# A change to a kernel

A Trainium2 kernel in raw Bass. Each change is traced through the code before it is run; then its result is given, and at the end why.

## The inputs

The reference program's inputs, by name, type and shape:

~~~text
L0_attn_x: float32 [16, 512, 256]
L0_attn_Wq: float32 [256, 256]
L0_attn_bq: float32 [256]
L0_attn_Wk: float32 [256, 256]
L0_attn_bk: float32 [256]
L0_attn_Wv: float32 [256, 256]
L0_attn_bv: float32 [256]
L0_attn_gamma: float32 [256]
L0_attn_beta: float32 [256]
L0_ffn_router_w: float32 [8, 256]
L0_ffn_experts_bias: float32 [8]
L0_ffn_w1: float32 [8, 256, 512]
L0_ffn_w3: float32 [8, 256, 512]
L0_ffn_w2: float32 [8, 512, 256]
L0_ffn_sw1: float32 [1, 256, 512]
L0_ffn_sw3: float32 [1, 256, 512]
L0_ffn_sw2: float32 [1, 512, 256]
~~~

## The kernel

This version passes the check below. Parts that the changes do not touch are left out, as marked.

~~~python
from contextlib import ExitStack
import concourse.bass as bass
from concourse import mybir
ALU = mybir.AluOpType
ACT = mybir.ActivationFunctionType
AX_X = mybir.AxisListType.X
F32 = mybir.dt.float32
R32 = mybir.dt.float32r
BF16 = mybir.dt.bfloat16
U32 = mybir.dt.uint32
I32 = mybir.dt.int32
P = 128
# ... lines 13 to 19 stand in the diff
def chain(engine, sem, per_batch):
    at = [0, 0]
    def begin(batch):
        at[:] = [batch, 0]
    def mark(ins):
        at[1] += 1
        ins.then_inc(sem, 1)
    def link(ins):
        mark(ins)
        engine.wait_ge(sem, at[0] * per_batch + at[1])
    def end():
        assert at[1] == per_batch, tuple(at)
    return begin, mark, link, end
def attention_phase(nc, t, part_dram, xn_dram, rows_dram, top, place):
    B, S, C = t["x"].shape
    H = 16
    D = C // H
    NT = S // P
    NC = C // P
    HT = H // NC
    E = t["rw"].shape[0]
    NPAIR = len(PART_PAIRS)
    ROW_MASK = NPAIR * D
    ROWS_S = ROW_MASK + 1
# ... lines 44 to 52 stand in the diff
        def ps(name, shape, dt=F32):
            return ctx.enter_context(nc.psum_tensor(name, shape, dt))
# ... lines 55 to 60 stand in the diff
        zeros = sb("zeros", [P, rows_dram.shape[2] * C // P])
        lg, top8, place8 = sb("lg", [P, NT, E]), sb("top8", [P, NT, 8]), sb("place8", [P, NT, 8], U32)
        gamma_b, beta_b, bv_b = sb("gamma_b", [P, C]), sb("beta_b", [P, C]), sb("bv_b", [P, C])
        rbias_b = sb("rbias_b", [P, E])
        one = sb("one", [1, 1])
        bcol = sb("bcol", [P, 2 * NC])
        wqk = [sb(f"wqk_{s}", [P, NC, 2 * NC, P], R32) for s in "hl"]
        wv = [sb(f"wv_{s}", [P, NC, C + E], R32) for s in "hl"]
        x_sb, xn = sb("x_sb", [P, NT, C]), sb("xn", [P, NT, C])
        ln_a, ln_q, ln_t = sb("ln_a", [P, NT, C]), sb("ln_q", [P, NT, C]), sb("ln_t", [P, NT, C])
        lanes = sb("lanes", [P, NT, 16])
        brow, browp = ln_q[0:1, 0:2].rearrange("p t c -> p (t c)"), ln_q[0:1, 2:4].rearrange("p t c -> p (t c)")
        rw_sb = ln_t[0:E, 0]
        tree1, tree2, tree3 = sb("tree1", [P, NT, 8]), sb("tree2", [P, NT, 4]), sb("tree3", [P, NT, 2])
# ... lines 75 to 92 stand in the diff
        y = sb("y", [P, NT, C])
        junk, vs = sb("junk", [P, NT, C], BF16), sb("vs", [P, NT])
        sm2 = sb("sm2", [P, 9, NT])
        s_ps = [ps(f"s_ps{i}", [P, S]) for i in range(2)]
        st_ps = [ps(f"st_ps{i}", [P, S]) for i in range(2)]
        misc = [ps(f"misc{i}", [P, 512]) for i in range(2)]
# ... lines 99 to 111 stand in the diff
        qk_written, aug_loaded, nm_ready, neg_ps, neg_out, neg_stored, neg_loaded = (
            [sem(f"{n}{i}") for i in range(2)] for n in (
                "qk_written", "aug_loaded", "nm_ready", "neg_ps", "neg_out", "neg_stored", "neg_loaded"))
        AUG_DMAS = 2 * NPAIR + 2
        s_units = []
        for half_ in range(2):
            for q in reversed(range(NT)):
                keys = P * (q + 1)
                heads = S // keys
                s_units += [(q, h, heads, keys) for h in range(HH * half_, HH * (half_ + 1), heads)]
        st_units = []
        for g in range(GROUPS):
            for j in range(NT):
                heads = S // (S - P * j)
                st_units += [(g, j, h, heads) for h in range(0, GH, heads)]
        NU = len(s_units)
        NU2 = NU // 2
        assert len(st_units) == NU and NU % 4 == 0
        first_unit = {(g, j): min(u for u, v in enumerate(st_units) if v[:2] == (g, j))
                      for g in range(GROUPS) for j in range(NT)}
        last_unit = {(g, j): max(u for u, v in enumerate(st_units) if v[:2] == (g, j))
# ... lines 133 to 142 left out
        AT_RELU = 4
        AT_OUT_SQUARE = 12
        AT_SQUARE = 9
# ... lines 146 to 152 stand in the diff
        K_BANK, V_BANK, O_BANK = (1, 0, 0, 1), (0, 1, 1, 0), (0, 0, 1, 0)
# ... lines 154 to 159 stand in the diff
            def static(i):
                body(i, i % 2, 1 <= i <= B, 0 <= i < B, 0 <= i + 1 < B, 0 <= i + 2 < B, 0 <= i + 3 < B)
            for i in range(-3, 2):
# ... lines 163 to 170 left out
        def _(sp):
            wst = qf[:].rearrange("p a (c n) -> p a c n", c=NC)
# ... lines 173 to 178 left out
            for dst, src in ((gamma_b, t["gamma"]), (beta_b, t["beta"]), (bv_b, t["bv"]), (rbias_b, t["rb"])):
                sp.dma_start(dst[:], src.rearrange("(a n) -> a n", a=1).to_broadcast([P, src.shape[0]])
# ... lines 181 to 184 left out
            def store_norm(b):
                await_(sp, xn_ready, b + 1)
                sp.dma_start(xn_dram[b].rearrange("(t p) c -> p t c", p=P), xn[:]).then_inc(xn_stored, 16)
                for k in range(2):
                    sp.dma_start(rows_dram[b, k].rearrange("(p r) c -> p (r c)", p=P), zeros[:]).then_inc(cleared, 16)
            def store_parts(b, tt):
                if tt == 0:
# ... lines 192 to 221 stand in the diff
                    await_(sp, qk_written[1], 16 * 2 * (i + 2))
                    load_aug(i + 1, 1 - par, 1)
                if attend:
                    load_neg(i, par, 1)
                if project:
# ... lines 227 to 230 left out
                if project:
                    store_parts(i + 2, 0)
                    await_(sp, qk_written[0], 16 * 2 * (i + 3))
# ... lines 234 to 237 left out
                if attend:
# ... lines 239 to 242 left out
                if project:
                    if attend:
                        await_(sp, st_scored, NU * i + NU2)
                    load_aug(i + 2, par, 0)
                    store_parts(i + 2, 1)
                if maxima:
# ... lines 249 to 254 left out
        def _(pool):
            gp = nc.gpsimd
            gp.memset(identf[:], 1.0).then_inc(consts, 1)
# ... lines 258 to 300 stand in the diff
                    await_(pool, res_in, 32 * i)
                    for q in range(NT):
                        gp.tensor_tensor(res[:, q], res[:, q], beta_b[:], ALU.add).then_inc(res_ready, 1)
# ... lines 304 to 330 stand in the diff
        @block.scalar
        def _(act):
            fn = nc.scalar.activation
            def exps(b, u):
                g, j, h, heads = st_units[u]
                w = S - P * j
                await_(act, st_scored, NU * b + u + 1)
                if u == first_unit[g, j]:
                    await_(act, pv_done, NPV * b + NT * g + j - 1)
                fn(pT[:, j % 2, h:h + heads, 0:w], unit_view(st_ps[u % 2], heads, w), ACT.Exp).then_inc(exp_done, 1)
# ... lines 341 to 344 left out
            def copy_neg(b, tt):
                await_(act, neg_ps[tt], b + 1)
                await_(act, neg_stored[tt], 16 * b)
                fn(negT[:, tt], misc[1][0:2 * HH, 0:S // 2].bitcast(BF16), ACT.Copy).then_inc(neg_out[tt], 1)
            def x_high(b, c):
                await_(act, xt_ps, NC * b + c + 1)
                fn(xhl[:, 0, c], misc[1 - c][:], ACT.Copy).then_inc(xh_done, 1)
            def tile_out(b, k):
# ... lines 353 to 359 stand in the diff
                fn(qf[:, u], misc[K_BANK[k]][:], ACT.Relu, bias=bcol[:, u:u + 1], scale=scale).then_inc(qf_ready, 1)
            await_(act, bcol_ok, 1)
            def body(i, par, tail, attend, maxima, project, norm):
                for s in range(NU):
                    if attend:
# ... lines 365 to 367 left out
                    if s == AT_NEG_OUT[1] and attend:
                        copy_neg(i, 1)
                    if s == AT_RELU and maxima:
                        await_(act, v_out, NT * (i + 2))
                        await_(act, pv_done, NPV * i)
                        fn(v_aug[1 - par][:, :, :, 0:D], vtmp[:].rearrange("p t (h d) -> p t h d", h=H),
                           ACT.Relu).then_inc(vaug_done, 1)
                    if s in AT_X and project:
                        x_high(i + 2, AT_X.index(s))
                    if s in AT_K and project:
                        tile_out(i + 2, AT_K.index(s))
# ... lines 379 to 383 left out
                    if s == AT_COPY[0] and attend:
                        copy_out(i, 0)
                    if s == AT_MASK and project:
                        await_(act, mk_ps, i + 3)
                        await_(act, mk_stored, 16 * (i + 2))
                        fn(mkT[:], misc[1][0:2 * NT, 0:P // 2].bitcast(BF16), ACT.Copy).then_inc(mk_out, 1)
                    if s == AT_COPY[1] and attend:
                        copy_out(i, 1)
                    if s == AT_NEG_OUT[0] and maxima:
                        copy_neg(i + 1, 0)
                    if s == AT_SQUARE and norm:
                        await_(act, a_ready, i + 4)
                        fn(ln_t[:], ln_a[:], ACT.Square).then_inc(sq_done, 1)
                    if s == AT_COPY[2] and attend:
# ... lines 398 to 400 left out
        def _(dve):
            vec = nc.vector
            _, setup_mark, setup, _ = chain(dve, setup_sem, 0)
            vec.memset(v_aug[0][:, :, :, D + 1:32], 0.0)
            vec.memset(v_aug[1][:, :, :, D + 1:32], 0.0)
# ... lines 406 to 413 stand in the diff
            for a in range(2):
                for c in range(NC):
                    src = wst[:, a, c].rearrange("p (t h d) -> p t d h", t=NC, h=HT)
                    hi, lo = (w[:, c, NC * a:NC * (a + 1)].rearrange("p t (d h) -> p t d h", h=HT) for w in wqk)
                    for tt in range(NC):
                        setup(vec.tensor_copy(hi[:, tt], src[:, tt]))
                        setup_mark(vec.tensor_tensor(lo[:, tt], src[:, tt], hi[:, tt].bitcast(F32), ALU.subtract))
            setup(vec.tensor_copy(wv[0][:, :, 0:C], wst[:, 2]))
            setup(vec.tensor_tensor(wv[1][:, :, 0:C], wst[:, 2], wv[0][:, :, 0:C].bitcast(F32), ALU.subtract))
# ... lines 423 to 430 left out
            vec.tensor_tensor(wv[1][:, :, C:C + E], rwp, wv[0][:, :, C:C + E].bitcast(F32), ALU.subtract
                              ).then_inc(rw_cut, 1)
            await_(dve, bcol_ps, 1)
            vec.tensor_scalar(bcol[:, 0:NC], misc[1][:, 0:NC], float(D) ** -0.5, None, ALU.mult)
# ... lines 435 to 464 left out
            def ln_var_fold(b):
                fold4(lanes[:, :, 0:4], lanes[:, :, 4:8], sm[:, SUM], ln)
                vec.tensor_scalar(sm[:, V1], sm[:, SUM], 1.0 / C, LN1_EPS, ALU.mult, ALU.add).then_inc(v1_ready, 1)
# ... lines 468 to 476 left out
            def ln_root_end(b):
# ... lines 478 to 480 left out
                ln(vec.tensor_tensor(s[REM], s[SH], s[SL], ALU.mult))
                ln(vec.scalar_tensor_tensor(s[T3], s[REM], -2.0, s[T2], ALU.mult, ALU.add))
                ln(vec.tensor_tensor(s[T2], s[SL], s[SL], ALU.mult))
                ln(vec.tensor_tensor(s[REM], s[T3], s[T2], ALU.subtract))
                ln(vec.tensor_tensor(s[T3], s[REM], s[R1], ALU.mult))
                ln(vec.scalar_tensor_tensor(s[ROOT], s[T3], 0.5, s[D1], ALU.mult, ALU.add))
                ln_mark(vec.reciprocal(s[RD], s[ROOT]))
                ln(vec.tensor_scalar(s[DH].bitcast(U32), s[ROOT].bitcast(U32), HIGH_BITS, None, ALU.bitwise_and))
                ln_mark(vec.tensor_tensor(s[DL], s[ROOT], s[DH], ALU.subtract))
                ln(vec.tensor_scalar(s[NRD], s[RD], -1.0, None, ALU.mult))
            def ln_quotient(b):
                for i in range(NT):
                    last = vec.tensor_scalar(ln_q[:, i], ln_a[:, i], sm[:, RD, i:i + 1], None, ALU.mult)
                ln(last)
            def ln_quotient_bits(b):
                vec.tensor_scalar(ln_q[:].bitcast(U32), ln_q[:].bitcast(U32), HIGH_BITS, None, ALU.bitwise_and
                                  ).then_inc(q_ready, 1)
            def ln_masks(b):
                await_(dve, normed, b + 1)
                ln(vec.tensor_reduce(lanes[:], xn[:].rearrange("p t (k l) -> p t l k", l=16), AX_X, ALU.add))
            def ln_masks_end(b):
                fold(lanes[:], sm[:, SUM], ln)
                ln(vec.tensor_scalar(msk[:], sm[:, SUM], 0.0, None, ALU.not_equal))
                await_(dve, mk_ps, b)
                ln_mark(vec.tensor_scalar(mq[:, b], msk[:], 1.0, None, ALU.mult))
                ln_mark(vec.tensor_scalar(mk[:, 0], msk[:], 1.0, None, ALU.mult))
                vec.tensor_scalar(mk[:, 1], msk[:], 1.0, -MASKED, ALU.subtract, ALU.mult).then_inc(xn_ready, 1)
            def x_low(b, c):
# ... lines 509 to 518 stand in the diff
                    await_(dve, vaug_done, b)
                    await_(dve, top_chain, 3 * b)
                bank = misc[V_BANK[q]]
                vec.tensor_tensor(vtmp[:, q], bank[:, 0:C], bv_b[:], ALU.add)
                vec.tensor_tensor(lg[:, q], bank[:, C:C + E], rbias_b[:], ALU.add).then_inc(v_out, 1)
            def find_top(b):
                dve.wait_ge(v_out, NT * (b + 1))
# ... lines 526 to 528 left out
                last.then_inc(top_chain, 1)
                dve.wait_ge(top_chain, 3 * b + 1)
                vec.tensor_scalar(top[:, b], top8[:, :, 0:2], 1.0, None, ALU.mult)
                for i in range(NT):
                    last = vec.max_index(place8[:, i], top8[:, i], lg[:, i])
                last.then_inc(top_chain, 1)
                dve.wait_ge(top_chain, 3 * b + 2)
                vec.tensor_scalar(place[:, b], place8[:, :, 0:2], 1.0, None, ALU.mult).then_inc(top_chain, 1)
            def row_maximum(b, u):
                q, h, heads, keys = s_units[u]
                await_(dve, s_scored, NU * b + u + 1)
                vec.tensor_reduce(mx[:, q, h:h + heads], unit_view(s_ps[u % 2], heads, keys), AX_X, ALU.max
                                  ).then_inc(s_max, 2)
            def minus_maxima(b, tt):
                m = mx[:, :, HH * tt:HH * (tt + 1)]
                await_(dve, s_max, 2 * NU * b + 2 * NU2 * (tt + 1))
                await_(dve, neg_ps[tt], b)
                neg(vec.tensor_scalar(nm[:, tt, :, 0], m, -1.0, None, ALU.mult))
                vec.scalar_tensor_tensor(nm[:, tt, :, 1], m, -1.0, nm[:, tt, :, 0], ALU.mult, ALU.subtract
                                         ).then_inc(nm_ready[tt], 1)
            def normalise(b, g):
# ... lines 550 to 552 left out
                vec.reciprocal(rsum[:], om[:, :, :, D]).then_inc(chain_norm, 1)
                await_(dve, chain_norm, 2 * (GROUPS * b + g) + 1)
                vec.tensor_tensor(rsum[:], rsum[:], mq[:, b].rearrange("p (t o) -> p t o", o=1).to_broadcast(
                    [P, NT, GH]), ALU.mult).then_inc(chain_norm, 1)
                await_(dve, chain_norm, 2 * (GROUPS * b + g) + 2)
                yg = y[:, :, GH * D * g:GH * D * (g + 1)].rearrange("p t (h d) -> p t h d", h=GH)
                vec.tensor_tensor(yg, om[:, :, :, 0:D], rsum[:].rearrange("p t (h o) -> p t h o", o=1).to_broadcast(
                    [P, NT, GH, D]), ALU.mult).then_inc(o_normed, 1)
# ... lines 561 to 570 left out
            def out_variance(b):
                await_(dve, vs_done, b + 1)
                vec.tensor_scalar(s2[2], vs[:], 1.0 / C, LN2_EPS, ALU.mult, ALU.add).then_inc(v2_ready, 1)
            def out_scale(b):
# ... lines 575 to 577 left out
                out(vec.tensor_tensor(s2[6], s2[5], s2[3], ALU.add))
                out(vec.tensor_scalar(s2[7], s2[6], 0.5, None, ALU.mult))
                out(vec.reciprocal(s2[8], s2[7]))
                out_end()
            def out_gamma(b):
                for i in range(NT):
                    last = vec.scalar_tensor_tensor(y[:, i], y[:, i], sm2[:, 8, i:i + 1], gamma_b[:], ALU.mult, ALU.mult)
                last.then_inc(y_scaled, 1)
            def body(i, par, tail, attend, maxima, project, norm):
                for s in range(NU):
                    if maxima:
# ... lines 589 to 601 left out
                            out_scale(i - 1)
                        if s == AT_OUT[4]:
                            out_gamma(i - 1)
# ... lines 605 to 612 stand in the diff
                            find_top(i + 2)
                    if maxima and s in (NU2 - 1, NU - 1):
                        minus_maxima(i + 1, s // NU2)
                    if attend:
# ... lines 617 to 651 left out
        def _(pe):
            mm, tp = nc.tensor.matmul, nc.tensor.transpose
# ... lines 654 to 659 left out
            for u in range(2 * NC):
                last = mm(misc[1][:, u:u + 1], browp[0:1, P * u:P * (u + 1)], one[:], start=True, stop=True)
# ... lines 662 to 664 left out
            def three(out, lhs, rhs, first, last):
                for n, (a, c) in enumerate(((0, 0), (0, 1), (1, 0))):
                    ins = mm(out, lhs[a], rhs[c], start=first and n == 0, stop=last and n == 2)
                return ins
            def transposes(b, c):
                for i in range(NT):
                    last = tp(misc[1 - c][:, P * i:P * (i + 1)], xn[:, i, P * c:P * (c + 1)], identf[:])
                last.then_inc(xt_ps, 1)
            def project_tile(b, k):
                u = TILE_ORDER[k]
# ... lines 675 to 677 left out
                last.then_inc(qk_ps, 1)
            def values(b, q):
                for c in range(NC):
                    last = three(misc[V_BANK[q]][:, 0:C + E], [xhl[:, a, c, P * q:P * (q + 1)] for a in range(2)],
                                 [w[:, c] for w in wv], c == 0, c == NC - 1)
                last.then_inc(v_ps, 1)
# ... lines 684 to 718 stand in the diff
                await_(pe, exp_done, NU * b + last_unit[g, j] + 1)
                if j == 0:
                    await_(pe, ot_copied, GROUPS * b + g - 1)
                for n in range(GH):
                    last = mm(oT[g % 2][32 * n:32 * (n + 1), P * j:S], v_aug[par][:, j, GH * g + n],
# ... lines 724 to 731 left out
            def body(i, par, tail, attend, maxima, project, norm):
                for s in range(NU):
                    b = i + 2
                    if s == AT_NEG[1] and attend:
                        if tail:
                            await_(pe, o_normed, GROUPS * i - 1)
                        else:
                            await_(pe, v_out, NT * (i + 2) - 1)
                        maxima_rows(i, 1)
                    if s == AT_ROWS[3] and tail:
                        await_(pe, v_out, NT * (min(i + 2, B) if isinstance(i, int) else i + 2))
                        await_(pe, o_normed, GROUPS * i - 2)
                        output_rows(i - 1, 3)
                    if project:
                        if s == AT_X[0]:
                            await_(pe, xn_ready, b + 1)
                            await_(pe, neg_out[1], i + 1)
                            await_(pe, v_out, NT * b)
# ... lines 750 to 758 left out
                        if s == AT_MASK:
                            await_(pe, qf_ready, 2 * NC * b + 1)
                            mask_rows(b)
                        if s == AT_K[2]:
                            await_(pe, qf_ready, 2 * NC * b + 2)
                            project_tile(b, 2)
                        if s == AT_K[3]:
                            await_(pe, mk_out, b + 1)
                            project_tile(b, 3)
                    if s == AT_ROWS[0] and attend:
                        if project:
                            await_(pe, qf_ready, 2 * NC * b + 3)
                        await_(pe, o_normed, GROUPS * i)
                        output_rows(i, 0)
                    if s == AT_NEG[0] and maxima:
                        if project:
                            await_(pe, qf_ready, 2 * NC * b + 4)
                        await_(pe, neg_out[1], i + 1)
                        maxima_rows(i + 1, 0)
                    if project:
                        if s == AT_V[0]:
                            await_(pe, qf_ready, 2 * NC * b + 3)
                            await_(pe, o_normed, GROUPS * i + 1)
                            values(b, 0)
                        if s == AT_V[1]:
                            await_(pe, qf_ready, 2 * NC * b + 4)
                            await_(pe, neg_out[0], i + 2)
                            values(b, 1)
                    if s == AT_ROWS[1] and attend:
                        if project:
                            await_(pe, v_out, NT * b + 1)
                        await_(pe, o_normed, GROUPS * i + 1)
                        output_rows(i, 1)
                    if project:
                        if s == AT_V[2]:
                            await_(pe, v_out, NT * b + 2)
                            values(b, 2)
                        if s == AT_V[3]:
                            await_(pe, v_out, NT * b + 1)
                            await_(pe, o_normed, GROUPS * i + 2)
                            values(b, 3)
                    if s == AT_ROWS[2] and attend:
                        if project:
                            await_(pe, v_out, NT * b + 3)
                        if maxima:
# ... lines 804 to 815 stand in the diff
                                    weigh(i, par, g, j)
            iterations(pe, body)
def routed_chunks(tokens, experts, size):
    return (2 * tokens + experts * (size - 1)) // size
def ffn_phase(nc, t, part_dram, xn_dram, rows_dram, top, place, out):
    B, S, C = t["x"].shape
    E, _, HID = t["w1"].shape
    NT, NC, NH = S // P, C // P, HID // P
    TILES = B * NT
    CHUNKS = routed_chunks(B * S, E, S)
    HALF = B // 2
# ... lines 827 to 829 left out
    results_dram = nc.dram_tensor("expert_results", (CHUNKS * S, C), F32, kind="Internal").ap()
    row_list = rows_dram.rearrange("b k r c -> (b k r) c")
    with ExitStack() as ctx:
        def sb(name, shape, dt=F32):
            return ctx.enter_context(nc.sbuf_tensor(name, shape, dt))
# ... lines 835 to 840 left out
        w_up = [[sb(f"w_up_{s}{i}", [P, 2, NC, HID], R32) for s in "hl"] for i in range(2)]
        w_dn = [[sb(f"w_dn_{s}{i}", [P, NH, C], R32) for s in "hl"] for i in range(2)]
# ... lines 843 to 847 left out
        rows = sb("rows", [P, 4, NT, C])
# ... lines 849 to 854 left out
        both, ranks = (yo[:].rearrange("p (a t) c -> p a (t c)", a=2)[:, a].rearrange("p (t e) -> p t e", e=E)
                       for a in range(2))
# ... lines 857 to 1010 left out
        def _(pool):
            gp = nc.gpsimd
            gp.memset(ident[:], 1.0).then_inc(consts, 1)
            gp.memset(tri[:], 1.0).then_inc(consts, 1)
            gp.iota(chunk_at_i[:], pattern=[[S, CHUNKS]], base=0, channel_multiplier=0).then_inc(consts, 1)
            for k in range(E):
                gp.memset(iota[:, k:k + 1], float(k)).then_inc(consts, 1)
            pool.wait_ge(consts, 3 + E)
            gp.affine_select(out=ident[:], in_=ident[:], compare_op=ALU.is_equal, fill=0.0, base=0,
                             pattern=[[-1, P]], channel_multiplier=1).then_inc(consts, 1)
            gp.affine_select(out=tri[:], in_=tri[:], compare_op=ALU.is_ge, fill=0.0, base=-1,
                             pattern=[[1, P]], channel_multiplier=-1).then_inc(consts, 1)
            def cut_low(k, par):
                for q in range(PIECES):
                    high, low, raw = piece(q, par)
                    pool.wait_ge(w_high, k * PIECES + (q + 1))
                    gp.tensor_tensor(low, raw, high.bitcast(F32), ALU.subtract).then_inc(w_low, 1)
            def scatter(b):
                pool.wait_ge(rows_in[b % 4], 16 * (b // 4 + 1))
                for k in range(2):
                    for i in range(NT):
                        at = slot[:, k, NT * b + i:NT * b + i + 1]
                        gp.indirect_dma_start(row_list, bass.IndirectOffsetOnAxis(ap=at, axis=0), rows[:, b % 4, i],
                                              None).then_inc(scattered[b % 4], 16)
            def gather(c):
                if c >= 3:
                    pool.wait_ge(final_done, c - 2)
                for k in range(2):
                    for i in range(NT):
                        at = slot[:, k, NT * c + i:NT * c + i + 1]
# ... lines 1041 to 1099 left out
        def _(dve):
# ... lines 1101 to 1103 left out
            wide = [P, TILES, E]
            vec.memset(ones[:], 1.0)
            vec.tensor_tensor(gate[:, 0], tops[:, :, 1], tops[:, :, 0], ALU.subtract).then_inc(diff_ready, 1)
            dve.wait_ge(consts, N_CONSTS)
# ... lines 1108 to 1111 left out
            vec.tensor_tensor(bothb[:], pick[:, 0], pick[:, 1], ALU.add).then_inc(both_ready, 1)
# ... lines 1113 to 1152 left out
            def tile(n, par, m):
# ... lines 1154 to 1156 left out
                vec.tensor_tensor(hf[:, m % 2], sil[:, m % 2], gu[m % 2][:, 1], ALU.mult).then_inc(h_done, 1)
# ... lines 1158 to 1165 left out
            def add_shared(n, c, par):
                dve.wait_ge(y_ready, n + 1)
                dve.wait_ge(acc_in[par], 8 * (c - par) + 16)
                at = acc[:, c] if not known(c) else acc[:, c % HALF]
                vec.tensor_tensor(at, yp[:], at, ALU.add).then_inc(y_out, 1)
# ... lines 1171 to 1193 left out
            def complete(c, k, results):
# ... lines 1195 to 1199 left out
                for i in range(NT):
                    at = acc[:, c % HALF, i]
# ... lines 1202 to 1228 left out
        def _(pe):
            mm, tp = nc.tensor.matmul, nc.tensor.transpose
# ... lines 1231 to 1285 left out
            pe.wait_ge(consts, N_CONSTS)
# ... lines 1287 to 1292 left out
def program(nc, t, out):
    B, S, C = t["x"].shape
    E, NT = t["rw"].shape[0], S // P
# ... lines 1296 to 1321 left out
~~~

## The check

Each version is built for the chip and then run in the instruction-level simulator with its race detector on. The run must end, and the outputs must be finite and agree with the reference within bounds. A version can fail by a data race, a semaphore race, a deadlock, NaN or inf, wrong values, a read of memory that it has not written, or a refusal by the build. The simulator fills memory that was never written with NaN and refuses most reads of bytes that still belong to an earlier tile.

## Change 1, to the kernel above

~~~diff
--- before.py
+++ after.py
@@ -13,7 +13,8 @@
 HIGH_BITS = 0xFFFFF000
 MASKED = -float(2**32)
 LN1_EPS, LN2_EPS = 1e-5, 1e-8
-PART_PAIRS = [(0, 0), (1, 0), (0, 1), (1, 1), (0, 2), (2, 0)]
+PART_PAIRS = [(0, 0), (1, 0), (0, 1)]
+HALF_ROWS = 64
 def await_(engine, sem, count):
     if not isinstance(count, int) or count > 0:
         engine.wait_ge(sem, count)
@@ -44,9 +45,9 @@
     ROWS_ST = ROWS_S + 2
     GROUPS, GH = H // 4, 4
     HH = H // 2
-    part_scr = nc.dram_tensor("part_scr", (2, 3, NC, P, S), BF16, kind="Internal").ap()
-    mask_scr = nc.dram_tensor("mask_scr", (2, S), BF16, kind="Internal").ap()
-    neg_scr = nc.dram_tensor("neg_scr", (2, 2 * HH, S), BF16, kind="Internal").ap()
+    part_scr = nc.dram_tensor("part_scr", (2, 2, NC, P, S), F32, kind="Internal").ap()
+    mask_scr = nc.dram_tensor("mask_scr", (2, S), F32, kind="Internal").ap()
+    neg_scr = nc.dram_tensor("neg_scr", (2, 2 * HH, S), F32, kind="Internal").ap()
     with ExitStack() as ctx:
         def sb(name, shape, dt=F32):
             return ctx.enter_context(nc.sbuf_tensor(name, shape, dt))
@@ -55,6 +56,7 @@
         def sem(name):
             return ctx.enter_context(nc.semaphore(name))
         identf, identb = sb("identf", [P, P]), sb("identb", [P, P], BF16)
+        pickf, pick_rows = sb("pickf", [P, 2, P]), sb("pick_rows", [P, 2, P], BF16)
         cmaskf = sb("cmaskf", [P, 2, P])
         cmask = sb("cmask", [P, 2, P], BF16)
         half = sb("half", [P, NT])
@@ -75,18 +77,18 @@
         sm = sb("sm", [P, 20, NT])
         msk, mq = sb("msk", [P, NT]), sb("mq", [P, B, NT])
         mk = sb("mk", [P, 2, NT], BF16)
-        mkT = sb("mkT", [2 * NT, P], BF16)
+        mkT = sb("mkT", [2 * NT, P], R32)
         res, osum = sb("res", [P, NT, C]), sb("osum", [P, NT, C])
         xhl = sb("xhl", [P, 2, NC, S], R32)
-        qf, r1 = sb("qf", [P, 2 * NC, S]), sb("r1", [P, 2 * NC, S])
-        parts = sb("parts", [P, 3, 2 * NC, S], BF16)
+        qf, product = sb("qf", [P, 2 * NC, S]), sb("product", [P, NT, C])
+        parts = sb("parts", [P, 2, 2 * NC, S], R32)
         vtmp = sb("vtmp", [P, NT, C])
-        q_aug = [sb(f"q_aug{i}", [P, H, S], BF16) for i in range(2)]
-        k_aug = [sb(f"k_aug{i}", [P, H, S], BF16) for i in range(2)]
+        q_aug = [sb(f"q_aug{i}", [P, HH, S], R32) for i in range(2)]
+        k_aug = [sb(f"k_aug{i}", [P, HH, S], R32) for i in range(2)]
         v_aug = [sb(f"v_aug{i}", [P, NT, H, 32]) for i in range(2)]
         mx = sb("mx", [P, NT, H])
         nm = sb("nm", [P, 2, NT, 2, HH], BF16)
-        negT = sb("negT", [2 * HH, 2, S], BF16)
+        negT = sb("negT", [2 * HH, 2, S], R32)
         pT = sb("pT", [P, 2, GH, S])
         oTs = sb("oTs", [P, 2, S])
         rsum = sb("rsum", [P, NT, GH])
@@ -99,13 +101,13 @@
         oT = [ps(f"oT{i}", [P, 512]) for i in range(2)]
         (w_in, rows_in, consts, consts_dve, w_cut, rw_ps, rw_cut, setup_sem, bcol_ps, bcol_ok, pads, x_in,
          a_ready, sq_done, v1_ready, s1_ready, xn_ready, xt_ps, xh_done, xl_done, xn_stored, cleared,
-         top_chain, qk_ps, qf_ready, r1_done, b1_done, b2_done, v_ps, v_out, vaug_done, mk_ps, mk_out,
+         top_chain, qk_ps, qf_ready, low_done, v_ps, v_out, vaug_done, mk_ps, mk_out,
          mk_stored, s_scored, s_max, st_scored, exp_done, pv_done, ot_copied, o_ps, o_normed, res_in,
          res_ready, osum_ready, a2_ready, vs_done, v2_ready, s2_ready, y_scaled, y_done, y_stored, chain_ln,
          chain_neg, chain_out, chain_norm, chain_quot, q_ready, normed) = [sem(n) for n in (
              "w_in rows_in consts consts_dve w_cut rw_ps rw_cut setup_sem bcol_ps bcol_ok pads x_in a_ready "
              "sq_done v1_ready s1_ready xn_ready xt_ps xh_done xl_done xn_stored cleared top_chain qk_ps "
-             "qf_ready r1_done b1_done b2_done v_ps v_out vaug_done mk_ps mk_out mk_stored s_scored s_max "
+             "qf_ready low_done v_ps v_out vaug_done mk_ps mk_out mk_stored s_scored s_max "
              "st_scored exp_done pv_done ot_copied o_ps o_normed res_in res_ready osum_ready a2_ready vs_done "
              "v2_ready s2_ready y_scaled y_done y_stored chain_ln chain_neg chain_out chain_norm chain_quot "
              "q_ready normed").split()]
@@ -146,7 +148,6 @@
         AT_NORMALISE = (23, 29, 40, 5)
         AT_OUT = (9, 10, 13, 15, 16)
         AT_X_LOW = (5, 8)
-        AT_SECOND = (11, 13, 17, 23)
         AT_V_OUT = (26, 28, 31, 33)
         AT_TOP = 38
         AT_NORM = (1, 2, 3, 14, 15, 18, 20, 24, 26, 41, 42)
@@ -154,6 +155,9 @@
         S0, V1, R0, Q1, T1, D1, R1, SH, SL, REM, T2, T3, ROOT, RD, NRD, DH, DL, SUM, MEAN = (
             2, 1, 0, 3, 4, 5, 6, 7, 8, 9, 10, 11, 12, 13, 14, 15, 16, 17, 18)
         TILE_ORDER = [t_ + NC * w for t_ in range(NC) for w in range(2)]
+        def rows_of(par, tt, rows):
+            first = HALF_ROWS * ((tt + par) % 2)
+            return slice(first, first + rows)
         def unit_view(bank, heads, width):
             return bank[:, 0:heads * width].rearrange("p (h k) -> p h k", h=heads)
         def iterations(engine, body):
@@ -192,30 +196,31 @@
                     for k in range(2):
                         await_(sp, aug_loaded[k], 16 * AUG_DMAS * b)
                 for w in range(2):
-                    await_(sp, b2_done, 2 * NC * b + 2 * tt + w + 1)
+                    await_(sp, low_done, 2 * NC * b + 2 * tt + w + 1)
                     sp.dma_start(part_scr[w, :, tt].rearrange("a r n -> r a n"),
-                                 parts[:, :, tt + NC * w, :]).then_inc(qk_written[tt], 16)
+                                 parts[:, :, tt + NC * w, :].bitcast(F32)).then_inc(qk_written[tt], 16)
             def store_masks(b):
                 await_(sp, mk_out, b + 1)
-                sp.dma_start(mask_scr.rearrange("w (t p) -> (w t) p", p=P), mkT[:]).then_inc(mk_stored, 16)
+                sp.dma_start(mask_scr.rearrange("w (t p) -> (w t) p", p=P), mkT[:].bitcast(F32)).then_inc(mk_stored, 16)
             def load_aug(b, par, tt):
-                heads = slice(HH * tt, HH * (tt + 1))
+                first = rows_of(par, tt, 0).start
                 for n, (qp, kp) in enumerate(PART_PAIRS):
                     for w, part, dst in ((0, qp, q_aug[par]), (1, kp, k_aug[par])):
-                        sp.dma_start(dst[n * D:(n + 1) * D, heads].rearrange("d h n -> d (h n)"),
+                        sp.dma_start(dst[first + n * D:first + (n + 1) * D].rearrange("d h n -> d (h n)").bitcast(F32),
                                      part_scr[w, part, tt].rearrange("(d h) n -> d (h n)", h=HT)
                                      ).then_inc(aug_loaded[tt], 16)
                 await_(sp, mk_stored, 16 * (b + 1))
                 for w, dst in ((0, q_aug[par]), (1, k_aug[par])):
-                    sp.dma_start(dst[ROW_MASK:ROW_MASK + 1, heads], mask_scr[w:w + 1].rearrange(
+                    sp.dma_start(dst[first + ROW_MASK:first + ROW_MASK + 1].bitcast(F32), mask_scr[w:w + 1].rearrange(
                         "p (o n) -> p o n", o=1).to_broadcast([1, HH, S])).then_inc(aug_loaded[tt], 16)
             def load_neg(b, par, tt):
                 await_(sp, neg_out[tt], b + 1)
-                sp.dma_start(neg_scr[tt], negT[:, tt]).then_inc(neg_stored[tt], 16)
+                sp.dma_start(neg_scr[tt], negT[:, tt].bitcast(F32)).then_inc(neg_stored[tt], 16)
                 await_(sp, neg_stored[tt], 16 * (b + 1))
-                sp.dma_start(q_aug[par][ROWS_S:ROWS_ST, HH * tt:HH * (tt + 1)].rearrange("a h n -> a (h n)"),
+                first = rows_of(par, tt, 0).start
+                sp.dma_start(q_aug[par][first + ROWS_S:first + ROWS_ST].rearrange("a h n -> a (h n)").bitcast(F32),
                              neg_scr[tt].rearrange("(a h) n -> a (h n)", a=2)).then_inc(neg_loaded[tt], 16)
-            await_(sp, pads, 2)
+            await_(sp, pads, 4)
             def body(i, par, tail, attend, maxima, project, norm):
                 if maxima:
                     await_(sp, st_scored, NU * i)
@@ -258,43 +263,47 @@
             gp.memset(cmaskf[:], 0.0).then_inc(consts, 1)
             gp.memset(half[:], 0.5).then_inc(consts, 1)
             gp.memset(one[:], 1.0).then_inc(consts, 1)
-            await_(pool, consts, 4)
+            gp.memset(pickf[:], 1.0).then_inc(consts, 1)
+            await_(pool, consts, 5)
             gp.affine_select(out=identf[:], in_=identf[:], compare_op=ALU.is_equal, fill=0.0, base=0,
                              pattern=[[-1, P]], channel_multiplier=1).then_inc(consts, 1)
-            gp.affine_select(out=cmaskf[:, 0], in_=cmaskf[:, 0], compare_op=ALU.is_ge, fill=MASKED, base=0,
-                             pattern=[[-1, P]], channel_multiplier=1).then_inc(consts, 1)
-            gp.affine_select(out=cmaskf[:, 1], in_=cmaskf[:, 1], compare_op=ALU.is_ge, fill=MASKED, base=0,
-                             pattern=[[1, P]], channel_multiplier=-1).then_inc(consts, 1)
-            await_(pool, consts, 7)
+            for hh in range(2):
+                await_(pool, consts, 6 + 4 * hh)
+                at = slice(HALF_ROWS * hh, HALF_ROWS * (hh + 1))
+                for a in range(2):
+                    gp.affine_select(out=pickf[at, a], in_=pickf[at, a], compare_op=ALU.is_equal, fill=0.0,
+                                     base=HALF_ROWS * a, pattern=[[-1, P]], channel_multiplier=1
+                                     ).then_inc(consts, 1)
+                gp.affine_select(out=cmaskf[at, 0], in_=cmaskf[at, 0], compare_op=ALU.is_ge, fill=MASKED, base=0,
+                                 pattern=[[-1, P]], channel_multiplier=1).then_inc(consts, 1)
+                gp.affine_select(out=cmaskf[at, 1], in_=cmaskf[at, 1], compare_op=ALU.is_ge, fill=MASKED,
+                                 base=-HALF_ROWS, pattern=[[1, P]], channel_multiplier=-1).then_inc(consts, 1)
+            await_(pool, consts, 14)
             for k in range(2):
-                gp.memset(k_aug[k][ROW_MASK:P], 1.0).then_inc(pads, 1)
-                await_(pool, pads, k + 1)
-            def second(b, k):
+                for hh in range(2):
+                    gp.memset(k_aug[k][HALF_ROWS * hh + 32:HALF_ROWS * (hh + 1)].bitcast(F32), 1.0).then_inc(pads, 1)
+                    await_(pool, pads, 2 * k + hh + 1)
+            def low(b, k):
                 u = TILE_ORDER[k]
                 await_(pool, qf_ready, 2 * NC * b + k + 1)
-                gp.tensor_tensor(r1[:, u], qf[:, u], parts[:, 0, u], ALU.subtract).then_inc(r1_done, 1)
-            def third(b, k):
-                u = TILE_ORDER[k]
-                await_(pool, b1_done, 2 * NC * b + k + 1)
-                gp.tensor_tensor(parts[:, 2, u], r1[:, u], parts[:, 1, u], ALU.subtract).then_inc(b2_done, 1)
+                gp.tensor_tensor(parts[:, 1, u], qf[:, u], parts[:, 0, u].bitcast(F32), ALU.subtract
+                                 ).then_inc(low_done, 1)
             quot_begin, _, quot, quot_end = chain(pool, chain_quot, 5)
             def quotient(b):
                 quot_begin(b)
                 wide = [P, NT, C]
                 high_root, low_root, minus_reciprocal = (
                     sm[:, k].rearrange("p (t o) -> p t o", o=1).to_broadcast(wide) for k in (DH, DL, NRD))
-                product = r1[:, 0:2].rearrange("p a (t c) -> p (a t) c", c=C)
                 await_(pool, q_ready, b + 1)
-                await_(pool, b1_done, 2 * NC * b)
                 quot(gp.tensor_tensor(ln_t[:], ln_q[:], high_root, ALU.mult))
                 quot(gp.tensor_tensor(ln_t[:], ln_t[:], ln_a[:], ALU.subtract))
-                quot(gp.tensor_tensor(product, ln_q[:], low_root, ALU.mult))
-                quot(gp.tensor_tensor(ln_t[:], ln_t[:], product, ALU.add))
-                quot(gp.tensor_tensor(product, ln_t[:], minus_reciprocal, ALU.mult))
+                quot(gp.tensor_tensor(product[:], ln_q[:], low_root, ALU.mult))
+                quot(gp.tensor_tensor(ln_t[:], ln_t[:], product[:], ALU.add))
+                quot(gp.tensor_tensor(product[:], ln_t[:], minus_reciprocal, ALU.mult))
                 quot_end()
                 await_(pool, xn_stored, 16 * b)
                 await_(pool, xt_ps, NC * b)
-                gp.tensor_tensor(xn[:], ln_q[:], product, ALU.add).then_inc(normed, 1)
+                gp.tensor_tensor(xn[:], ln_q[:], product[:], ALU.add).then_inc(normed, 1)
             await_(pool, rows_in, 16 * 7)
             def body(i, par, tail, attend, maxima, project, norm):
                 if tail:
@@ -304,27 +313,22 @@
                     await_(pool, o_normed, GROUPS * i)
                     gp.tensor_tensor(osum[:], osum[:], y[:], ALU.add).then_inc(osum_ready, 1)
                 if project:
-                    second(i + 2, 0)
-                    second(i + 2, 1)
-                    third(i + 2, 0)
+                    low(i + 2, 0)
+                    low(i + 2, 1)
                 if tail:
                     await_(pool, v2_ready, i)
                     gp.tensor_tensor(sm2[:, 3], sm2[:, 2], half[:], ALU.pow).then_inc(s2_ready, 1)
-                if project:
-                    third(i + 2, 1)
                 if norm:
                     await_(pool, v1_ready, i + 4)
                     gp.tensor_tensor(sm[:, 2], sm[:, 1], half[:], ALU.pow).then_inc(s1_ready, 1)
                 if project:
-                    second(i + 2, 2)
+                    low(i + 2, 2)
                 if tail:
                     await_(pool, y_scaled, i)
                     await_(pool, res_ready, NT * i)
                     gp.tensor_tensor(y[:], y[:], res[:], ALU.add).then_inc(y_done, 1)
                 if project:
-                    second(i + 2, 3)
-                    third(i + 2, 2)
-                    third(i + 2, 3)
+                    low(i + 2, 3)
                 if norm:
                     quotient(i + 3)
             iterations(pool, body)
@@ -353,7 +357,7 @@
                 u = TILE_ORDER[k]
                 await_(act, qk_ps, 2 * NC * b + k + 1)
                 if k == 0:
-                    await_(act, b2_done, 2 * NC * b)
+                    await_(act, low_done, 2 * NC * b)
                 await_(act, qk_written[k // 2], 32 * b)
                 scale = float(D) ** -0.5 if u < NC else 1.0
                 fn(parts[:, 0, u], misc[K_BANK[k]][:], ACT.Relu, bias=bcol[:, u:u + 1], scale=scale)
@@ -406,8 +410,9 @@
             vec.memset(v_aug[0][:, :, :, D:D + 1], 1.0)
             vec.memset(v_aug[1][:, :, :, D:D + 1], 1.0)
             vec.memset(zeros[:], 0.0)
-            await_(dve, consts, 7)
+            await_(dve, consts, 14)
             vec.tensor_copy(identb[:], identf[:])
+            vec.tensor_copy(pick_rows[:], pickf[:])
             vec.tensor_copy(cmask[:], cmaskf[:]).then_inc(consts_dve, 1)
             await_(dve, w_in, 48)
             wst = qf[:].rearrange("p a (c n) -> p a c n", c=NC)
@@ -509,10 +514,6 @@
                 await_(dve, xh_done, NC * b + c + 1)
                 vec.tensor_tensor(xhl[:, 1, c], misc[1 - c][:], xhl[:, 0, c].bitcast(F32), ALU.subtract
                                   ).then_inc(xl_done, 1)
-            def second_part(b, k):
-                await_(dve, r1_done, 2 * NC * b + k + 1)
-                u = TILE_ORDER[k]
-                vec.tensor_copy(parts[:, 1, u], r1[:, u]).then_inc(b1_done, 1)
             def values_out(b, q):
                 await_(dve, v_ps, NT * b + q + 1)
                 if q == 0:
@@ -605,8 +606,6 @@
                     if project:
                         if s in AT_X_LOW:
                             x_low(i + 2, AT_X_LOW.index(s))
-                        if s in AT_SECOND:
-                            second_part(i + 2, AT_SECOND.index(s))
                         if s in AT_V_OUT:
                             values_out(i + 2, AT_V_OUT.index(s))
                         if s == AT_TOP:
@@ -684,35 +683,60 @@
             def mask_rows(b):
                 tp(misc[1][0:2 * NT, 0:P // 2].bitcast(BF16), mk[:].rearrange("p a t -> p (a t)"), identb[:]
                    ).then_inc(mk_ps, 1)
-            def row_scores(b, par, u):
+            def row_waits(b, u):
                 if u % NU2 == 0:
                     await_(pe, aug_loaded[u // NU2], 16 * AUG_DMAS * (b + 1))
                 await_(pe, s_max, 2 * NU * b + 2 * (u - 1))
+            def row_score(par, u, n):
                 q, h0, heads, keys = s_units[u]
-                v = unit_view(s_ps[u % 2], heads, keys)
-                for n in range(heads):
-                    mm(v[:, n], q_aug[par][0:ROWS_S, h0 + n, P * q:P * (q + 1)], k_aug[par][0:ROWS_S, h0 + n, 0:keys],
-                       start=True, stop=False)
-                    last = mm(v[:, n, keys - P:keys], identb[:], cmask[:, 0], start=False, stop=True)
-                last.then_inc(s_scored, 1)
+                at, h = rows_of(par, u // NU2, ROWS_S), h0 + n - HH * (u // NU2)
+                mm(unit_view(s_ps[u % 2], heads, keys)[:, n], q_aug[par][at, h, P * q:P * (q + 1)],
+                   k_aug[par][at, h, 0:keys], start=True, stop=False)
+            def row_mask(par, u, n, a):
+                q, h0, heads, keys = s_units[u]
+                at, skip = rows_of(par, u // NU2, HALF_ROWS), HALF_ROWS * a
+                return mm(unit_view(s_ps[u % 2], heads, keys)[:, n, keys - P + skip:keys], pick_rows[at, a],
+                          cmask[at, 0, 0:P - skip], start=False, stop=a == 1)
             def maxima_rows(b, tt):
                 await_(pe, nm_ready[tt], b + 1)
                 for q in range(NT):
                     last = tp(misc[1][0:2 * HH, (P // 2) * q:(P // 2) * (q + 1)].bitcast(BF16),
                               nm[:, tt, q].rearrange("p a h -> p (a h)"), identb[:])
                 last.then_inc(neg_ps[tt], 1)
-            def column_scores(b, par, u):
+            def column_waits(b, u):
                 if u % NU2 == 0:
                     await_(pe, neg_loaded[u // NU2], 16 * (b + 1))
                 await_(pe, exp_done, NU * b + u - 1)
+            def column_score(par, u, n):
                 g, j, h0, heads = st_units[u]
-                v = unit_view(st_ps[u % 2], heads, S - P * j)
-                for n in range(heads):
-                    h = GH * g + h0 + n
-                    mm(v[:, n], k_aug[par][0:ROWS_ST, h, P * j:P * (j + 1)], q_aug[par][0:ROWS_ST, h, P * j:S],
-                       start=True, stop=False)
-                    last = mm(v[:, n, 0:P], identb[:], cmask[:, 1], start=False, stop=True)
-                last.then_inc(st_scored, 1)
+                at, h = rows_of(par, u // NU2, ROWS_ST), GH * (g % 2) + h0 + n
+                mm(unit_view(st_ps[u % 2], heads, S - P * j)[:, n], k_aug[par][at, h, P * j:P * (j + 1)],
+                   q_aug[par][at, h, P * j:S], start=True, stop=False)
+            def column_mask(par, u, n, a):
+                g, j, h0, heads = st_units[u]
+                at, wide = rows_of(par, u // NU2, HALF_ROWS), HALF_ROWS * (a + 1)
+                return mm(unit_view(st_ps[u % 2], heads, S - P * j)[:, n, 0:wide], pick_rows[at, a],
+                          cmask[at, 1, P - wide:P], start=False, stop=a == 1)
+            def scores(i, par, s, rows, columns):
+                row_heads, column_heads = s_units[s][2] if rows else 0, st_units[s][3] if columns else 0
+                if rows:
+                    row_waits(i + 1, s)
+                if columns:
+                    column_waits(i, s)
+                for n in range(max(row_heads, column_heads)):
+                    if n < row_heads:
+                        row_score(1 - par, s, n)
+                    if n < column_heads:
+                        column_score(par, s, n)
+                    for a in range(2):
+                        if n < row_heads:
+                            last = row_mask(1 - par, s, n, a)
+                            if a == 1 and n == row_heads - 1:
+                                last.then_inc(s_scored, 1)
+                        if n < column_heads:
+                            last = column_mask(par, s, n, a)
+                            if a == 1 and n == column_heads - 1:
+                                last.then_inc(st_scored, 1)
             def weigh(b, par, g, j):
                 if (g, j) == (0, 0):
                     await_(pe, vaug_done, b + 1)
@@ -804,12 +828,11 @@
                             await_(pe, neg_out[0], i + 2)
                         await_(pe, neg_out[1], i + 1)
                         output_rows(i, 2)
-                    if maxima:
-                        row_scores(i + 1, 1 - par, s)
                     if tail and s < 2:
                         weigh(i - 1, 1 - par, GROUPS - 1, NT - 2 + s)
+                    if maxima or attend:
+                        scores(i, par, s, maxima, attend)
                     if attend:
-                        column_scores(i, par, s)
                         for g in range(GROUPS):
                             for j in range(NT):
                                 if last_unit[g, j] + 2 == s:
~~~

### Trace

1. The hunks, in order.
- `PART_PAIRS` drops to three pairs; `HALF_ROWS = 64`.
- `part_scr` (two parts), `mask_scr` and `neg_scr` become F32.
- New `pickf` and `pick_rows` `[P, 2, P]`.
- `mkT`, `parts`, `q_aug`, `k_aug` and `negT` become R32; `q_aug` and `k_aug` hold `HH` heads; `r1` becomes `product`.
- `r1_done`, `b1_done`, `b2_done` give way to `low_done`; `AT_SECOND` goes.
- `rows_of` picks partition base 0 or 64.
- Sync: DMAs use `.bitcast(F32)` and `first`; `pads` wait 4.
- Pool: selects per half, `consts` counts, pad memsets, `low`, `quotient` on `product`; the body calls `low`.
- ACT waits on `low_done`. DVE waits `consts` 14, copies `pick_rows`, loses `second_part`.
- PE: `scores` interleaves row and column matmuls; `weigh` of the tail moves before it.

2. Shapes. `neg_scr[tt]` with `HH` = 8 heads and `h=HT` requires `HT` = 8, so `NC` = 2, `C` = 256, `D` = 16. `fn(xhl[:, 0, c], misc[1 - c][:], ...)` with `misc` `[P, 512]` gives `S` = 512, `NT` = 4. Then `ROW_MASK` = 48, `ROWS_S` = 49, `ROWS_ST` = 51, all inside a 64-row half. `NU` = 2 × (8 + 8 + 4 + 2) = 44, `NU2` = 22, and `st_units` has 4 + 4 + 2 + 1 = 11 per group. So `u // NU2` covers groups 0, 1 and then 2, 3, matching `GH * (g % 2) + h0 + n`.

3. Space per partition. `q_aug` and `k_aug` stay at 16384 bytes each (16 × 512 × 2 before, 8 × 512 × 4 now). `parts` grows 12288 to 16384, `r1` 8192 becomes `product` 4096, `negT` gains 2048, `mkT` 256, `pickf` 1024, `pick_rows` 512. Net growth is 3840 bytes; the total cannot be formed from the printed lines.

4. `consts`. Five memsets give 5, the `identf` select 6, the first half four more (10), the second half 14. The waits are 5, 6, 10, 14, each the full count issued before it. DVE waits for 14. Any PE wait on constants is in lines left out.

5. Pads. Each memset covers rows 32 to 63 or 96 to 127 of `k_aug[k]` with 1.0, followed by its own wait; four increments meet `await_(sp, pads, 4)`. Loads overwrite rows 0 to 48 of a half, leaving 49 and 50 at 1.0 for the two negative-maximum rows. Every row below 51 has a writer.

6. Do the halves collide across batches? For batch parity `par`, `tt` = 0 lands at `64 * par` and `tt` = 1 at the other half of the same tensor. `load_aug(i + 2, par, 0)` follows `await_(sp, st_scored, NU * i + NU2)`, the last column reader of that half. `load_aug(i + 1, 1 - par, 1)` follows `await_(sp, st_scored, NU * i)`. `AUG_DMAS` = 2 × 3 + 2 = 8 equals six part DMAs plus two mask DMAs. `load_neg` writes rows 49 and 50, which row scores (49 rows) do not read.

7. Mask values. Within a half, local partition `k`: `pickf[k, a, m]` is 1 where `m = k + 64a`; `cmaskf[k, 0, n]` is 0 where `k >= n`. For `a` = 0, rows 0 to 63 get the mask over 128 columns. For `a` = 1, row `m` and column `64 + n` are masked when `n > m - 64`, which is causal. In the column form `cmaskf[k, 1, n]` is 0 where `n - 64 >= k`. With `a` = 0, column `c` reads `n = c + 64` and keeps `c >= k`. With `a` = 1, it keeps `c >= m`. This holds if the channel index counts from the operand's first partition; the Trainium skill does not say.

8. PSUM. In one slot rows use base `64 * ((tt + 1 - par) % 2)` and columns `64 * ((tt + par) % 2)`: opposite row tiles, writing `s_ps` and `st_ps`, different banks. The Trainium skill, PSUM — Partial Sum Buffer, states that writes from different row tiles into one bank collide. Bank reuse by unit `u` follows `s_max` at `2 * (u - 1)` and `exp_done` at `u - 1`, so at the switch, unit 22 waits until unit 20 was read and unit 23 until unit 21. Each head's `start=True` precedes its own two mask matmuls, and earlier heads of the bank are finished by then.

9. Removed waits. `quotient` loses `await_(pool, b1_done, 2 * NC * b)`, which guarded `r1` against the DVE copy. `product` is now touched by Pool only. Its last read increments `normed`; the next write comes after `q_ready`, and the DVE waits `normed` in `ln_masks`. `low` needs `parts[:, 0, u]` and `qf[:, u]`: it waits `qf_ready` as `second` did. Its write of `parts[:, 1, u]` sits behind ACT's `await_(act, qk_written[k // 2], 32 * b)`. `low_done` counts four per batch: batch 0 stores wait 1, 2, 3, 4, and ACT waits 4 for batch 1.

10. Precision. High plus low in float32r with pairs (0,0), (1,0), (0,1) is the scheme of `three`. The dropped low × low term is of second order, so the scores stay close.

11. Operand legality of the new float32r matmuls. `row_score` reads `q_aug[par][at, h, ...]` and `k_aug[par][at, h, 0:keys]` as R32. Who writes those bytes under that type? The writers are `sp.dma_start(dst[...]...bitcast(F32), ...)`, the mask and negative-row DMAs, and `gp.memset(k_aug[k][...].bitcast(F32), 1.0)`; all write as F32. The Trainium skill, DMA: Bandwidth & Descriptors, states that a float32r destination always casts and that casts run only from GpSimd. The bitcast makes these sync DMAs plain copies, so the DMAs are legal. The bits they carry were already rounded by ACT and Pool writing R32 `parts`, `mkT` and `negT`, and 1.0 is exact. By contrast `wqk`, `wv` and `xhl` are written by engines directly as R32. Whether the build demands such a producer, the Trainium skill does not say.

12. Tile shape. The float32r matmuls have 49 or 51 rows at base 0 or 64 and 128 output partitions. The Trainium skill, TensorE: Matmul & The Clock Gate, requires the row position to match the operands' start partition, one of 0, 32, 64, 96; both operands share `at`, as do `pick_rows[at, a]` and `cmask[at, ...]`.

13. Reordering `weigh` before `scores`. The tail `weigh` waits on `exp_done` for units 42 and 43 of the previous batch, which ACT reaches once `st_scored` from the previous trip arrives. `column_waits` at `s` = 0 needs `exp_done` at `NU * i - 1`, also earlier work. No cycle appears in the printed lines.

14. Weighing. Counts, halves, banks and mask arithmetic agree. No printed line produces a fault. The open points are builder behaviour: F32-typed writers of R32 operands, float32r on a half-height tile, the channel base in step 7, and space. The riskiest new access is `load_aug(i + 2, par, 0)` overwriting a half while the other half is in use, closed by `await_(sp, st_scored, NU * i + NU2)`. The forecast is a pass, with a refusal by the build the likeliest alternative.

Verdict before the run: it passes the check (chance of passing: 57 in 100).

### Result

The version passed the check. It also gave the right result on a Trainium2 chip.

## Why change 1 passed

A near version failed with a data race:

~~~text
RaceCondition: Serialization hazard (Pool instruction with Q7 core 4 reading SBUF partitions 64-79 then Pool instruction with Q7 core 0 reading SBUF partitions 64-79): the earlier instruction is Pool instruction #11 and engine Pool is only synchronized with Pool instructions through #9 when the current instruction issues; two Q7 cores both reading, or both writing, the same 16 SBUF partitions at the same time can corrupt data and hang the Pool engine (seen on trn2 hardware). Make the Pool engine wait for the earlier instruction's completion before it issues the current one.
Earlier instruction:
[cut]
~~~

From that version to this one:

~~~diff
--- before.py
+++ after.py
@@ -269,4 +269,5 @@
                              pattern=[[-1, P]], channel_multiplier=1).then_inc(consts, 1)
             for hh in range(2):
+                await_(pool, consts, 6 + 4 * hh)
                 at = slice(HALF_ROWS * hh, HALF_ROWS * (hh + 1))
                 for a in range(2):
~~~

The tightest place was the new Pool loop over `hh`. The `affine_select` on `identf[:]` starts at partition 0, so Q7 core 4 serves partitions 64-79. The selects on `pickf[at, a]` and `cmaskf[at, ...]` with `hh` = 1 start at partition 64, so core 0 serves the same partitions. The message states the deciding rule: two Q7 cores reading, or writing, the same 16 partitions at once can corrupt data and hang Pool on trn2. The Trainium skill, GPSIMD Engine Reference, adds that consecutive Pool instructions are no barrier between cores.

`await_(pool, consts, 6 + 4 * hh)` closes it. At `hh` = 0 it waits for 6, the five memsets plus the `identf` select; at `hh` = 1 it waits for 10. Without it the last wait is `await_(pool, consts, 5)`, and nothing orders the `identf` select before the base-64 selects. The pair in the message, core 4 then core 0 on partitions 64-79, is likely the `identf` select and the first `pickf[at, a]` select with `hh` = 1; the printed text names neither.

The kernel before the change also issued its selects with no wait between them, but all three covered whole tiles from partition 0, so each partition kept one core.

The trace in hindsight. Step 2 names the wrong tensor: `h=HT` stands on `part_scr` in `load_aug`, while `neg_scr[tt]` is split with `a=2`; the shapes it derives hold. Step 4 held the deciding line: it recounted the waits 5, 6, 10, 14 correctly, yet never said what 6 and 10 prevent, two Q7 cores on partitions 64-79. Step 14 named the `load_aug` overwrite as the riskiest access instead. Step 3 could not form a space total, and steps 4 and 13 rested on left-out lines. Steps 7, 11 and 12 rested on builder behaviour. The result settles these doubts for this kernel: it fits, the build accepts its F32-typed writers of `q_aug` and `k_aug` (the DMAs from the internal `part_scr`, `mask_scr` and `neg_scr`, and the Pool memsets) and float32r matmuls of 49 or 51 rows at base 64, and the mask values are right, also on the chip.

To carry over. When a change gives Pool instructions operands that start at a partition other than 0, map each instruction's Q7 cores from its start partition.
